# A change to a kernel

A Trainium2 kernel in raw Bass for eight cores. Each change is traced through the code before it is run; then its result is given, and at the end why.

## The kernel

This version passes the check below. Parts that the changes do not touch are left out, as marked.

~~~python
from contextlib import ExitStack
import numpy as np
import concourse.bass as bass
from concourse import mybir
F32 = mybir.dt.float32
BF16 = mybir.dt.bfloat16
ACT = mybir.ActivationFunctionType
ALU = mybir.AluOpType
AX = mybir.AxisListType
NCORES, BATCHES = 8, 2
GROUP = NCORES // BATCHES
P = 128
B, L, D = 1, 1024, 256
T = B * L // P
CT = 4
CH = T // CT
CW = CT * P
# ... lines 18 to 23 left out
H, HD = 16, 16
HG = 4
NG = B * H // HG
OUT6 = 6 * D
ADA_H = 64 * ((int(D * 4.0 * 2 / 3) + 255) // 64)
BANK = 512
MAGIC = 1.5 * 2.0 ** 23
def ranges(items):
    at, out = 0, {}
# ... lines 33 to 40 left out
W0, W0_COLS = ranges([("wi", KD * D), ("wf", KD * D), ("wg", KD * D), ("wo", KD * D),
                      ("up", KD * 2 * HID), ("down", KH * D)])
WL, WL_COLS = ranges([("qkv", KD * 3 * D), ("proj", KD * D), ("up", KD * HID), ("down", KH * D)])
VECS, VEC_LEN = ranges([
# ... lines 45 to 53 left out
LAYER_ROWS = [("L0_ni", "L0_nm2"), ("L1_vb", "L1_vb"), ("L2_vb", "L2_b_fc1"), ("L3_v_b", "L3_mlp_b2")]
# ... lines 55 to 62 left out
PMAX = 8
ROW_LOADS = 16 * (B + 1)
STACKS = 3
# ... lines 66 to 71 stand in the diff
WIDE_AT = 2 * KD * L + 2 * T * D
AHEAD_AT = RAW_AT - CT * (D + 24)
FIRST_WEIGHTED_AT = 3 * T * D
class Count:
    def __init__(self, sem):
        self.sem, self.base = sem, 0
    def upto(self, n):
        return self.sem, self.base + n
class Counts:
# ... lines 81 to 87 left out
    def close(self, **reached):
        for n, k in reached.items():
            self._all[n].base += k
class Chain:
    def __init__(self, count):
        self.sem, self.n = count.sem, 0
    def mark(self, ins):
        ins.then_inc(self.sem, 1)
        self.n += 1
    def settle(self, eng):
        eng.wait_ge(self.sem, self.n)
    def link(self, eng, ins):
        self.mark(ins)
        self.settle(eng)
class Memory:
    pass
def keep_warm(nc, m, bank, n):
    for _ in range(n):
        nc.tensor.transpose(m.ps[:, bank * BANK:bank * BANK + P], m.ident[:, :], m.ident[:, :])
def load_table(nc, m, act, function):
    m.act_chain.link(act, nc.scalar.activation(m.first_act[:, :], m.ones[:, 0:1], function))
def over_tiles(row, tiles=CT):
    return row.unsqueeze(1).to_broadcast([row.shape[0], tiles, row.shape[-1]])
class Arena:
    def __init__(self, whole):
        self.whole, self.at = whole, 0
    def f32(self, *shape):
        return self._take(shape, F32)
    def bf16(self, *shape):
        return self._take(shape, BF16)
    def _take(self, shape, dt):
# ... lines 119 to 127 left out
        if len(shape) > 1:
            names = " ".join(f"d{i}" for i in range(len(shape)))
            ap = ap.rearrange(f"p ({names}) -> p {names}", **{f"d{i}": s for i, s in enumerate(shape)})
        return ap
def condition(nc, m, S, io):
    c_in, c_later_in, na0_in, small_in, x_in, flags_in, rows_in = S("c_in", "c_later_in", "na0_in", "small_in", "x_in", "flags_in", "rows_in")
    ident_ready, ones_ready, row_step, cols_ready, c_quant, c_turned = S(
# ... lines 135 to 141 stand in the diff
    small_w_in = S(*(f"ada_in_{n}" for n in SMALL))
    wa4_in = S(*(f"wa4_in{j}" for j in range(pieces + 1)))
    raw_in = dict(zip(W0, S(*(f"raw_in{i}" for i in range(len(W0))))))
    dve_chain = m.dve_chain
    a = Arena(m.arena)
    n_small = ADA["wa4"][0]
    w_small = a.f32(n_small)
    w_big = a.f32(ADA["wa4"][1])
# ... lines 150 to 164 left out
    spare = [m.w[:, n_small:n_small + piece], m.w[:, W0["wo"][0]:W0["wo"][0] + piece], m.w[:, W0["wo"][0] + piece:W0["wo"][0] + 2 * piece]]
# ... lines 166 to 175 left out
        at, n = VECS[name]
        return io["vecs"][at:at + n].partition_broadcast(B)
    def part(name):
        at, n = ADA[name]
# ... lines 180 to 208 left out
    with nc.Block() as block:
        @block.sync
        def _(sp):
            sp.dma_start(row_a[0:B, 0:D], io["c"]).then_inc(c_in.sem, 16)
            sp.dma_start(na0, vec("L0_na0")).then_inc(na0_in.sem, 16)
            def small_weight(i):
                at, n = ADA[SMALL[i]]
                sp.dma_start(w_small[:, at:at + n], io["ada_w"][:, at:at + n]).then_inc(small_w_in[i].sem, 16)
# ... lines 217 to 225 left out
            for i in range(pieces):
                if i == 0:
                    sp.dma_start(m.X[:, :, :], io["x"].rearrange("b (t p) d -> p (b t) d", p=P)).then_inc(x_in.sem, 16)
                at = n_small + i * piece
                if i < LAST:
                    sp.dma_start(big[i], io["ada_w"][:, at:at + piece]).then_inc(wa4_in[i].sem, 16)
                    continue
# ... lines 233 to 247 stand in the diff
            sp.wait_ge(*flags_in.upto(16))
        @block.gpsimd
        def _(pool):
# ... lines 251 to 267 left out
            pool.wait_ge(*bias_in.upto(16))
            scale_bias = halves(ba4)[:, :, 1, :]
            pool.tensor_scalar(scale_bias, scale_bias, 1.0, None, ALU.add).then_inc(shift_ready.sem, 1)
        @block.scalar
        def _(act):
            def weight_sum(i):
                w, t = part(SMALL[i])
                act.wait_ge(*small_w_in[i].upto(16))
                nc.scalar.activation(t, w, ACT.Abs, accum_out=absums[:, i:i + 1]).then_inc(absum.sem, 1)
            def small_signs(i):
                w, t = part(SMALL[i])
                act.wait_ge(*shifted.upto(i + 1))
                nc.scalar.activation(t, w, ACT.Sign, bias=m.unshift[:, :]).then_inc(ternary.sem, 1)
            def big_sum(at, arrived, j, cols):
                act.wait_ge(*arrived.upto(16))
                act.wait_ge(*absum.upto(len(SMALL) + at))
                nc.scalar.activation(junk_big[:, 0:cols.stop - cols.start], big[j][:, cols], ACT.Abs,
                                     accum_out=absums[:, 8 + at:9 + at]).then_inc(absum.sem, 1)
            def big_signs(i):
                act.wait_ge(*shifted.upto(len(SMALL) + i + 1))
                if i == 0:
                    act.wait_ge(*row_step.upto(STEPS["wa3", "product"] + 1))
                if i >= 3:
                    act.wait_ge(*ternary.upto(len(SMALL) + i - 2))
                nc.scalar.activation(big_t[i], big[i], ACT.Sign, bias=m.unshift[:, :]).then_inc(ternary.sem, 1)
            def squares(tag):
                k, src, tmp = ADA_IN_OUT[tag][0], INS[tag], OUTS[tag]
                begin(act, tag, "squares")
                nc.scalar.activation(tmp[0:B, 0:k], src[0:B, 0:k], ACT.Square, accum_out=st[0:B, 0:1]).then_inc(row_step.sem, 1)
# ... lines 297 to 321 left out
            big_sum(1, wa4_in[1], 1, slice(0, piece))
# ... lines 323 to 325 left out
            big_sum(2, wa4_in[2], 2, slice(0, piece))
            ints("wa3")
            act.wait_ge(*c_turned.upto(1))
            nc.scalar.activation(m.cond_ints, m.ps[:, C_TURN:C_TURN + KD], ACT.Copy, bias=-MAGIC).then_inc(cols_ready.sem, 1)
            big_sum(3, wa4_in[3], 3, slice(0, piece))
# ... lines 331 to 336 stand in the diff
                act.wait_ge(*w_shifted.upto(i + 1))
                nc.scalar.activation(w, raw, ACT.Sign, bias=m.unshift[:, :])
        @block.tensor
        def _(pe):
            pe.wait_ge(*ones_ready.upto(3))
            pe.wait_ge(*ident_ready.upto(2))
            def sums(cols, lo, hi, done):
                nc.tensor.matmul(m.ps[:, SUMS:SUMS + hi - lo], m.ones[:, :], cols[:, lo:hi], start=True, stop=True).then_inc(done.sem, 1)
# ... lines 345 to 349 left out
            def product(tag):
                k_in, n_out = ADA_IN_OUT[tag]
                begin(pe, tag, "product")
                kb = k_in // P
                pe.wait_ge(*ternary.upto(WIDX[tag] + 1))
                for c0 in range(0, n_out, BANK):
                    for k in range(kb):
                        cw_ = min(BANK, n_out - c0)
                        w = part(tag)[1][:, k * n_out + c0:k * n_out + c0 + cw_]
                        mm = nc.tensor.matmul(m.ps[0:B, c0:c0 + cw_], xT_u[:, k, :], w, start=(k == 0), stop=(k == kb - 1))
                mm.then_inc(row_step.sem, 1)
            def columns_product(tag):
                k_in, n_out = ADA_IN_OUT[tag]
                begin(pe, tag, "product")
                pe.wait_ge(*ternary.upto(WIDX[tag] + 1))
# ... lines 365 to 382 left out
            def params_product():
                begin(pe, "wa4", "product")
                last_ks = (2 * LAST, 2 * LAST + 1)
                for i in range(LAST):
# ... lines 387 to 389 left out
                    if i == LAST - 1:
                        pe.wait_ge(*w_absum.upto(len(W0_GATES)))
                        nc.tensor.matmul(m.ps[:, W_SUMS:W_SUMS + len(W0_GATES)], m.ones[:, :], w_absums[:, 0:len(W0_GATES)],
                                         start=True, stop=True).then_inc(w_sums_mm.sem, 1)
                        pe.wait_ge(*sides.upto(2))
                        piece_product([minus[:, n:n + 1] for n in range(2)], below)
                    pe.wait_ge(*ternary.upto(len(SMALL) + i + 1))
                    mm = piece_product([xT_u[:, k, 0:1] for k in (2 * i, 2 * i + 1)], big_t[i], first=(i == 0), last=(i == LAST - 1))
                mm.then_inc(row_step.sem, 1)
            pe.wait_ge(*absum.upto(1))
# ... lines 400 to 402 left out
            pe.wait_ge(*absum.upto(2))
# ... lines 404 to 407 left out
            pe.wait_ge(*absum.upto(4))
# ... lines 409 to 419 left out
            pe.wait_ge(*absum.upto(len(SMALL) + pieces + 1))
            pe.wait_ge(*dve_absum.upto(1))
# ... lines 422 to 425 left out
        def _(dve):
            mark, settle, link = dve_chain.mark, lambda: dve_chain.settle(dve), lambda i: dve_chain.link(dve, i)
            def weight_scales(lo, hi):
                dve.wait_ge(*scales_mm.upto({0: 1, 1: 2, 2: 3}[lo]))
                for i in range(lo, hi):
                    k, n = ADA_IN_OUT[SMALL[i]]
                    mark(nc.vector.tensor_scalar(wmean[:, i:i + 1], m.ps[:, SUMS + i - lo:SUMS + i - lo + 1],
                                                 1.0 / (k * n), 1e-5, ALU.mult, ALU.max))
                settle()
                nc.vector.reciprocal(wscale[:, lo:hi], wmean[:, lo:hi]).then_inc(scales.sem, 1)
            def small_shift(i):
                w, _ = part(SMALL[i])
                dve.wait_ge(*scales.upto(min(i + 1, 3)))
                nc.vector.tensor_scalar(w, w, wscale[:, i:i + 1], MAGIC, ALU.mult, ALU.add).then_inc(shifted.sem, 1)
# ... lines 440 to 445 stand in the diff
                x = INS[tag][0:B, 0:k_in]
                begin(dve, tag, "mean")
# ... lines 448 to 452 left out
                nc.vector.tensor_reduce(st[0:B, 3:4], x, AX.X, ALU.max, apply_absolute_value=True).then_inc(row_step.sem, 1)
# ... lines 454 to 475 left out
            def weighted_columns():
# ... lines 477 to 485 left out
                nc.vector.tensor_reduce(cst[:, 0:2], col_tmp, AX.X, ALU.add).then_inc(row_step.sem, 1)
# ... lines 487 to 574 left out
            nc.vector.tensor_reduce(absums[:, 8 + pieces + 1:8 + N_SUMS], big[LAST][:, dve_tail], AX.X, ALU.add,
                                    apply_absolute_value=True).then_inc(dve_absum.sem, 1)
# ... lines 577 to 592 left out
            settle()
    S.close(rows_in=16, w_absum=len(W0_GATES), w_sums_mm=1, w_shifted=len(W0_GATES))
class RestWeights:
# ... lines 596 to 602 stand in the diff
        self.shifted_far, = S("w_shifted_far")
        self.parts = [(i, at) for i, name in enumerate(W0_REST) for at in range(0, W0[name][1], self.SUM_COLS)]
        assert list(W0)[3:] == list(W0_REST)
# ... lines 606 to 620 stand in the diff
        mm.then_inc(self.sums_mm.sem, 1)
    def weight_scales(self, dve, bank):
        ch, mean = self.m.dve_chain, self.m.wmean
        dve.wait_ge(*self.sums_mm.upto(1))
        for i, name in enumerate(W0_REST):
            ch.mark(self.nc.vector.tensor_scalar(mean[:, 3 + i:4 + i], self.m.ps[:, bank + i:bank + i + 1], 1.0 / (P * W0[name][1]), 1e-5,
                                                 ALU.mult, ALU.max))
        ch.settle(dve)
# ... lines 629 to 636 stand in the diff
    def shift_near(self, act):
        act.wait_ge(*self.scales.upto(1))
        for name, part, of in self.NEAR:
            i, w = W0_REST.index(name), self.raw(name)[:, self.piece(name, part, of)]
            self.nc.scalar.activation(w, w, ACT.Copy, scale=self.scale[:, i:i + 1], bias=MAGIC).then_inc(self.shifted.sem, 1)
    def shift_far(self, pool):
        pool.wait_ge(*self.scales.upto(1))
        for name, part, of in self.FAR:
            i, w = W0_REST.index(name), self.raw(name)[:, self.piece(name, part, of)]
            pool.tensor_scalar(w, w, self.scale[:, i:i + 1], MAGIC, ALU.mult, ALU.add).then_inc(self.shifted_far.sem, 1)
    def signs(self, act, name, part, of):
        if (name, part, of) in self.NEAR:
            act.wait_ge(*self.shifted.upto(self.NEAR.index((name, part, of)) + 1))
        else:
            act.wait_ge(*self.shifted_far.upto(self.FAR.index((name, part, of)) + 1))
        piece = self.piece(name, part, of)
        at = W0[name][0]
# ... lines 654 to 660 stand in the diff
        self.nc, self.m, self.io = nc, m, io
        self.sv = a.f32(VEC_LEN - SMALL_FIRST)[0:B, :]
        assert a.at <= AHEAD_AT
        self.cw = a.f32(COND_COLS)
        two = lambda ap: ap.rearrange("b (i d) -> b i d", i=2)
        at = B * PMAX * D
        self.shift_1, self.scale_1 = (two(m.prow[0:B, at + i * 2 * D:at + (i + 1) * 2 * D]) for i in range(2))
        self.small = a.f32(16)
        spare = m.w[:, W0_COLS:]
# ... lines 670 to 674 left out
        at, n = COND[name]
        cols = n // KD
# ... lines 677 to 689 left out
        at, n = COND[f"ada{i + 1}"]
        return self.cw[:, at:at + n], self.ada_t[:, i * n:(i + 1) * n]
    def magnitudes(self, act):
        act.wait_ge(*self.w_in.upto(16))
        for i in range(2):
            w = self.ada(i)[0]
            self.nc.scalar.activation(self.junk, w, ACT.Abs, accum_out=self.small[:, i:i + 1]).then_inc(self.absum.sem, 1)
            act.wait_ge(*self.absum.upto(i + 1))
    def sums(self, pe, bank):
        pe.wait_ge(*self.absum.upto(2))
        self.nc.tensor.matmul(self.m.ps[:, bank:bank + 2], self.m.ones[:, :], self.small[:, 0:2], start=True, stop=True).then_inc(self.sums_mm.sem, 1)
    def weight_scales(self, dve, bank):
# ... lines 702 to 705 left out
        self.nc.vector.reciprocal(self.small[:, 4:6], self.small[:, 2:4]).then_inc(self.scales.sem, 1)
# ... lines 707 to 717 left out
    def product(self, pe, j, bank):
        name, block = self.PARTS[j]
        if name == "Wt":
            x, cols = self.m.cond_cols[:, 1, :], slice(block * BANK, (block + 1) * BANK)
        else:
            x, cols = self.m.cond_cols[:, 0, :], slice(0, BANK)
        if name.startswith("ada"):
            pe.wait_ge(*self.ternary.upto(int(name[-1])))
            x = self.m.cond_ints
        out = self.m.ps[0:B, bank:bank + BANK]
        if not name.startswith("ada"):
            if j == 0:
                pe.wait_ge(*self.v_in.upto(16))
            bias = self.v("L1_bt" if name == "Wt" else f"L3_{name}_b")[:, block * BANK:(block + 1) * BANK]
            self.nc.tensor.matmul(out, self.m.ones[0:1, 0:B], bias, start=True, stop=False)
        for k in range(KD):
            mm = self.nc.tensor.matmul(out, x[:, k:k + 1], self.weight(name, k)[:, cols],
                                       start=(k == 0 and name.startswith("ada")), stop=(k == KD - 1))
        mm.then_inc(self.mm.sem, 1)
# ... lines 737 to 746 left out
    def read_row(self, act, j, bank):
        name = self.PARTS[j][0]
        act.wait_ge(*self.mm.upto(j + 1))
        scale = self.small[0:B, 5 + int(name[-1]):6 + int(name[-1])] if name.startswith("ada") else 1.0
        for h, (to, plus) in enumerate(self.targets(j)):
# ... lines 752 to 754 left out
        at, size = VECS[name]
# ... lines 756 to 759 left out
        mark, link = self.m.pool_chain.mark, lambda ins: self.m.pool_chain.link(pool, ins)
# ... lines 761 to 777 left out
    def done(self, pool):
        self.m.pool_chain.settle(pool)
        pool.memset(self.small[0:B, 15:16], 0.0).then_inc(self.step.sem, 1)
    def close(self, S):
        S.close(params_out=16)
# ... lines 783 to 786 left out
    at, n = PARAMS[f"L{layer}"]
# ... lines 788 to 790 left out
def load_weight_rows(sp, m, io, layer, rows_in):
    lo = VECS[LAYER_ROWS[layer][0]][0]
    hi = sum(VECS[LAYER_ROWS[layer][1]])
    sp.dma_start(m.srow[:, 0:hi - lo], io["vecs"][lo:hi].partition_broadcast(P)).then_inc(rows_in.sem, 16)
def raw_weights(m):
    return m.arena[:, RAW_AT:RAW_AT + WL_COLS]
def load_next_layer(sp, m, io, S, layer):
    film_in, = S("film_in")
    at = PARAMS[f"L{layer}"][0]
# ... lines 800 to 802 left out
    raw, raw_in = raw_weights(m), S(*(f"next_in_{n}" for n in WL))
    for name, done in zip(WL, raw_in):
        at, n = WL[name]
        sp.dma_start(raw[:, at:at + n], io[f"w{layer}"][:, at:at + n]).then_inc(done.sem, 16)
def hgrn_gates(nc, m, S, g, io):
    var_ready, rstd_ready, film_ready, weighted, quant_ready, turned, ints_ready, gates_mm, gates_read = S(
        "var_ready", "rstd_ready", "film_ready", "weighted", "quant_ready", "turned", "ints_ready", "gates_mm", "gates_read")
    a = Arena(m.arena)
    g.i, g.f, g.g = a.f32(T, D), a.f32(T, D), a.f32(T, D)
    u_of, mx = a.f32(2, 3, CT, D), a.f32(2, CT, D)
    ints = a.bf16(2, 3, KD, CW)
    bn, mv, ve, rstd = a.f32(2, CT, 6), a.f32(2, CT, 2), a.f32(2, CT), a.f32(2, CT)
    am, rec, cq = a.f32(2, 3, CT), a.f32(2, 3, CT), a.f32(2, 3, CT)
    dq, omf = a.f32(CH, 3, CT), a.f32(2, CT, D)
# ... lines 817 to 834 stand in the diff
    norm = [m.srow[:, w * D:(w + 1) * D] for w in range(3)]
    with nc.Block() as block:
        @block.sync
        def _(sp):
            later.load(sp)
        @block.vector
        def _(dve):
            mark, settle, link = ch.mark, lambda: ch.settle(dve), lambda i: ch.link(dve, i)
            for c in range(CH):
# ... lines 844 to 857 left out
                for t in tiles:
                    mark(nc.vector.bn_stats(bn[:, p, t, :], mx[:, p, t, :]))
                settle()
                for t in tiles:
                    mark(nc.vector.bn_aggr(mv[:, p, t, :], bn[:, p, t, :]))
                settle()
# ... lines 864 to 882 stand in the diff
                link(nc.vector.tensor_tensor(am[:, p, :, :], am[:, p, :, :], r3, ALU.mult))
                link(nc.vector.tensor_scalar(am[:, p, :, :], am[:, p, :, :], 1e-5, None, ALU.max))
                link(nc.vector.reciprocal(rec[:, p, :, :], am[:, p, :, :]))
                for w in range(3):
                    mark(nc.vector.tensor_scalar(dq[:, c, w, :], am[:, p, w, :], m.wmean[:, w:w + 1], None, ALU.mult))
# ... lines 888 to 895 left out
            later.weight_scales(dve, REST_SUMS)
            for c in range(CH):
# ... lines 898 to 923 stand in the diff
        def _(pe):
            def turn(c):
# ... lines 926 to 937 left out
            def gates(c):
                p = c % 2
                pe.wait_ge(*ints_ready.upto(6 * (c + 1)))
                if c:
                    pe.wait_ge(*gates_read.upto(3 * CT * c))
                    pe.wait_ge(*later.scales.upto(1))
# ... lines 944 to 950 left out
            def later_rows(js):
                for j in js:
# ... lines 953 to 968 stand in the diff
            def integers(c):
                for n in range(6):
# ... lines 971 to 973 left out
                    bank = fill_bank(("rows", 6 * c + n))
                    nc.scalar.activation(ints[:, c % 2, n // 2, n % 2, :], m.ps[:, bank:bank + CW], ACT.Copy,
                                         bias=-MAGIC).then_inc(ints_ready.sem, 1)
            def later_reads(js):
                for j in js:
# ... lines 979 to 988 stand in the diff
                    for t in range(CT):
                        act.wait_ge(*gates_mm.upto(CT * c + (t if w < 2 else t // 2 * 2 + 1) + 1))
                        at = t * BANK + w * D if w < 2 else CT * BANK + t * D
                        nc.scalar.activation(out[:, c * CT + t, :], m.ps[:, at:at + D], func,
# ... lines 993 to 1001 stand in the diff
    return later
def hgrn_scan(nc, m, S, g, later):
# ... lines 1004 to 1008 left out
    a.at = 3 * T * D
# ... lines 1010 to 1014 left out
    a.at = RAW_AT
    att = a.f32(2, CT, D)
    bn, mv, ve, rstd = a.f32(2, CT, 6), a.f32(2, CT, 2), a.f32(2, CT), a.f32(2, CT)
    am, rec, cq, dq = a.f32(2, CT), a.f32(2, CT), a.f32(2, CT), a.f32(2, CT)
# ... lines 1019 to 1022 left out
    wo = m.w[:, at_wo:at_wo + KD * D].rearrange("p (k n) -> p k n", k=KD)
# ... lines 1024 to 1164 left out
    S.close(chan_mm=4 * CH, chan_ready=4 * CH, scanned=KD * CH, back_mm=CH, normed=CH, var_ready=2 * CH,
            rstd_ready=2 * CH, quant_ready=CH, turned=2 * CH, ints_ready=2 * CH, out_mm=T, out_ready=T - CT, added=CH - 1)
    later.close(S)
def turn_chunk(nc, m, pe, src, c, rows_there, turned, read, tiles=CT):
# ... lines 1169 to 1189 left out
        at = 2 * BANK + t * D
# ... lines 1191 to 1194 left out
def rows_read(nc, m, act, att, c, out_mm, out_ready, added, dq=None):
    if c >= 2:
        act.wait_ge(*added.upto(c - 1))
    for t in range(CT):
        act.wait_ge(*out_mm.upto(CT * c + t // 2 * 2 + 2))
        at = 2 * BANK + t * D
        scale = 1.0 if dq is None else dq[:, c % 2, t:t + 1]
# ... lines 1202 to 1205 left out
    at = VECS[{2: "L2_b_proj", 3: "L3_proj_b"}[layer]][0] - VECS[LAYER_ROWS[layer][0]][0]
# ... lines 1207 to 1236 left out
def ternary_mlp(nc, m, S, io, layer):
# ... lines 1238 to 1245 left out
        at, n = table[name]
# ... lines 1247 to 1253 left out
        at = VECS["L2_vb"][0]
# ... lines 1255 to 1265 left out
    am, rec, cq = a.f32(2, CT), a.f32(2, CT), a.f32(2, CT)
# ... lines 1267 to 1271 left out
    film_ready, row_ss, weighted, rstd2_ready, hid_scale = S("film_ready", "row_ss", "weighted", "rstd2_ready", "hid_scale")
# ... lines 1273 to 1285 left out
    w_high, raw_in, biased = S("w_high", "next_in_qkv", "biased")
# ... lines 1287 to 1291 left out
    with nc.Block() as block:
# ... lines 1293 to 1296 left out
        def _(dve):
# ... lines 1298 to 1312 left out
            def row_film(c):
# ... lines 1314 to 1319 left out
                scale, shift = m.param(b, scale_row), m.param(b, shift_row)
# ... lines 1321 to 1355 left out
            def hidden_row(i):
                c, t, p = i // CT, i % CT, i % 2
                scale = dq[:, c % 2, t:t + 1]
# ... lines 1359 to 1636 left out
    S.close(w_high=1, next_in_qkv=16, hid_scale=T, film_ready=CH - 1, row_ss=CT * n_norm, weighted=CH - 1, rstd2_ready=n_norm, var_ready=CH - 1, rstd_ready=CH - 1, quant_ready=CH - 1, turned=2 * CH,
            ints_ready=2 * CH + 2 * T, up_mm=n_up * T,
            gate_ready=T, hid_ready=T if gated else 0, hid_var=T if gated else 0, hid_rstd=T if gated else 0,
            hid_normed=T if gated else 0, hid_quant=T, hid_turned=2 * T, out_mm=T, out_ready=T, added=pool_rows, pre_ready=0 if gated else T,
            biased=0 if gated else CH)
# ... lines 1642 to 1648 left out
    S.close(stored=16)
def dense_rows(nc, m, dve, ch, c, p, hf, bn, mv, ve, rstd, var_ready, rstd_there, eps, scale, shift, centred, x=None):
# ... lines 1651 to 1654 left out
    mark, settle, link = ch.mark, lambda: ch.settle(dve), lambda i: ch.link(dve, i)
# ... lines 1656 to 1692 left out
        a.at = AHEAD_AT
        self.rows, self.dq = a.f32(1, CT, D), a.f32(2, CT)
        self.bn, self.mv = a.f32(1, CT, 6), a.f32(1, CT, 2)
        self.ve, self.rstd, self.am, self.rec, self.cq, self.ss, self.rstd2 = (a.f32(1, CT) for _ in range(7))
# ... lines 1697 to 1753 left out
        link = lambda i: ch.link(dve, i)
        am, rec, cq, rstd2 = self.am[:, 0, :], self.rec[:, 0, :], self.cq[:, 0, :], self.rstd2[:, 0, :]
        dve.wait_ge(*self.weighted_ready.upto(1))
        link(nc.vector.tensor_reduce(am, self.weighted, AX.X, ALU.max, apply_absolute_value=True))
# ... lines 1758 to 1776 left out
    def close(self, S):
        S.close(**{f"{self.kind}_{n}": 1 for n in ("var", "rstd", "ready")})
        if self.layer == 0:
            S.close(**{f"{self.kind}_{n}": 1 for n in ("weighted", "rstd2", "quant")}, **{f"{self.kind}_squares": CT})
# ... lines 1781 to 1796 left out
        at, n = WL[name]
# ... lines 1798 to 1814 left out
    a.at = T * D
    qf = a.f32(4, CW)
    a.at = 2 * T * D + STACK_WORDS
# ... lines 1818 to 1823 left out
    am, rec, cq = a.f32(2, CT), a.f32(2, CT), a.f32(2, CT)
# ... lines 1825 to 1830 left out
    at, n = WL["qkv"]
# ... lines 1832 to 1839 left out
                sp.dma_start(m.cols[:, :], io["cols"]).then_inc(cols_in.sem, 16)
# ... lines 1841 to 2025 left out
    S.close(var_ready=CH - 1, rstd_ready=CH - 1, film_ready=CH - 1, turned=2 * CH, high_ready=2 * CH, low_ready=2 * CH if dense else 0, qk_mm=4 * CH,
            qk_high=4 * CH, qk_low=4 * CH, v_mm=2 * CH, v_ready=T, dq_mm=0 if dense else CH, dq_ready=0 if dense else CH,
            scaled=0 if dense else 4 * CH, qk_out0=32 * CH, qk_out1=32 * CH, cols_in=16 if layer == 1 else 0,
            rows_in=ROW_LOADS, film_in=16 * B)
# ... lines 2030 to 2055 left out
        a.at = 2 * T * D
# ... lines 2057 to 2060 left out
        self.io = io
    def load(self, sp, i):
        b, hg, _ = place(2 * i)
        cols = slice(b * L, (b + 1) * L)
# ... lines 2065 to 2067 left out
        cols = slice(c * HALF, (c + 1) * HALF)
        self._keys(sp, 0, place(0)[1], cols, cols, self.first_in)
    def load_first_queries(self, sp, c):
        cols = slice(c * HALF, (c + 1) * HALF)
        self._queries(sp, 0, place(0)[1], cols, cols, self.arrived[0] if c else self.first_in)
    def _rows(self, half, blk, hg, odd, cols):
        rows = self.io["qk"][half, blk + hg // 2, 64 * (hg % 2):64 * (hg % 2) + 64, cols]
# ... lines 2075 to 2088 left out
def attention(nc, m, S, io, layer):
# ... lines 2090 to 2114 left out
    scale = HD ** -0.5
# ... lines 2116 to 2129 left out
    done, last_turn = 0, steps
    for step in fills:
        upto = min(FIRST_UNITS + STEP_UNITS * (step + 1) + AHEAD_UNITS, units)
# ... lines 2133 to 2141 left out
        done = max(done, upto)
# ... lines 2143 to 2162 left out
    with nc.Block() as block:
# ... lines 2164 to 2208 left out
        def _(pe):
# ... lines 2210 to 2296 left out
            tiles, pair = list(early), 0
            for what in FIRST_FILLS:
# ... lines 2299 to 2301 left out
                else:
                    x = tiles.pop(0)
# ... lines 2304 to 2310 stand in the diff
                    warm_halves(*(HALF,) * WARM_TURN)
                fill(x)
# ... lines 2313 to 2334 left out
        def _(dve):
            def tile_max(x):
# ... lines 2337 to 2342 left out
                if h == 0:
                    dve.wait_ge(*pair_read.upto(u // 2 + 1))
                    more = above[:, u // 2, u % 2, :]
                    nc.vector.tensor_tensor_reduce(more, m.ps[:, bank:bank + BANK], more, 1.0, LOWEST, ALU.add, ALU.max,
                                                   accum_out=maxes[:, 0, col, 0:1]).then_inc(maxed.sem, 1)
                    return
                nc.vector.tensor_reduce(maxes[:, h % 2, col, half:half + 1], m.ps[:, bank:bank + BANK], AX.X, ALU.max).then_inc(maxed.sem, 1)
# ... lines 2350 to 2353 left out
            def negate(h):
# ... lines 2355 to 2357 left out
                nc.vector.tensor_reduce(neg[:, h % 2, :], maxes[:, h % 2, :, :] if h else maxes[:, 0, :, 0:1], AX.X, ALU.max, negate=True).then_inc(neg_ready.sem, 1)
# ... lines 2359 to 2434 left out
    loads = [len([i for i in range(NG) if i % STACKS == s]) for s in range(STACKS)]
    S.close(s_mm=units, maxed=units, pair_mm=FIRST_PAIRS, pair_read=FIRST_PAIRS, negated=1, neg_ready=NH, max_turned=NH, max_read=NH, st_mm=2 * steps,
            exped=2 * steps, pv_mm=steps, ot_ready=NH, o_turned=NH, normed=NH, v_copied=NG, preset=2, ones_set=2,
            row_in0=rows_of(NH - 2), row_in1=rows_of(NH - 1), w_high=len(high_pieces),
            **{f"next_in_{n}": 16 for n in LATER if layer == 1},
            first_in=16 * 3 * LOADS // 2, **{f"stack_in{s}": loaded(s, n) for s, n in enumerate(loads)})
def quantize_outputs(nc, m, dve, c):
    mark, link = m.dve_chain.mark, lambda i: m.dve_chain.link(dve, i)
    o, u = m.o[:, c * CT:(c + 1) * CT, :], m.v[:, c * CT:(c + 1) * CT, :]
    am, scale, dq = (m.out_scales[:, i, c, :] for i in range(3))
    link(nc.vector.tensor_reduce(am, o, AX.X, ALU.max, apply_absolute_value=True))
# ... lines 2446 to 2453 left out
def projection(nc, m, S, layer):
# ... lines 2455 to 2457 left out
    at, n = WL["proj"]
    w = [m.w[:, h * WL_COLS + at:h * WL_COLS + at + n].rearrange("p (k n) -> p k n", k=KD) for h in range(2 if dense else 1)]
    a = Arena(m.arena)
    a.at = 2 * T * D
    high, low, product = a.bf16(2, KD, CW), a.bf16(2, KD, CW), a.f32(T, D)
# ... lines 2463 to 2466 left out
    with nc.Block() as block:
# ... lines 2468 to 2516 left out
        def _(act):
# ... lines 2518 to 2526 left out
            for t in range(0 if dense else CT, 0 if dense else T):
                act.wait_ge(*out_mm.upto(t // 2 * 2 + 2))
                at = out_bank(t // CT, t % CT)
                done = nc.scalar.activation(product[:, t, :], m.ps[:, at:at + D], ACT.Copy,
                                            scale=m.out_scales[:, 2, t // CT, t % CT:t % CT + 1])
# ... lines 2532 to 2565 left out
    S.close(turned=2 * CH, high_ready=2 * CH, low_ready=2 * CH if dense else 0, quant_ready=0 if dense else CH - AHEAD, out_mm=T, scaled_out=(T if dense else T - CT) // 2)
def dense_mlp(nc, m, S, io, layer):
# ... lines 2568 to 2580 left out
        at, n = WL[name]
# ... lines 2582 to 2586 left out
        eps, rows, gate, bias = 1e-5, (4, 5), 6, lambda b: m.param(b, 7)
    else:
        at = VECS["L3_mlp_b2"][0] - VECS[LAYER_ROWS[3][0]][0]
        eps, rows, gate, bias = 1e-6, (2, 3), None, lambda b: m.srow[:, at:at + D]
    UP_BANKS, OUT_BANKS = 3, (3, 4, 6, 7)
    prepares = layer == 1
    w_absum, w_sums_mm, w_scales, w_scaled = S("w_absum", "w_sums_mm", "w_scales", "w_shifted")
    raw, raw_in = raw_weights(m), S(*(f"next_in_{n}" for n in WL))
# ... lines 2595 to 2598 left out
    with nc.Block() as block:
# ... lines 2600 to 2694 left out
        def _(pe):
            def turn(c):
                turn_chunk(nc, m, pe, hf[:, c % 2] if c else first.rows[:, 0], c, first.of(c, film_ready), turned, low_ready)
            def up(c):
# ... lines 2699 to 2707 left out
            def down(c):
# ... lines 2709 to 2729 left out
        def _(act):
# ... lines 2731 to 2744 left out
            def weight_sums(which):
                for i in which:
# ... lines 2747 to 2749 left out
                    nc.scalar.activation(junk[:, 0:raw_parts[i].shape[1]], raw_parts[i], ACT.Abs,
                                         accum_out=absums[:, i:i + 1]).then_inc(w_absum.sem, 1)
# ... lines 2752 to 2765 left out
    S.close(var_ready=CH - 1, rstd_ready=CH - 1, film_ready=CH - 1, turned=2 * CH, high_ready=2 * CH, low_ready=2 * CH, up_mm=KH * CH,
            gelu_ready=KH * CH, hid_high=KH * CH, hid_low=KH * CH, out_mm=T, out_ready=T - CT, gated=CT, biased=CH)
    if prepares:
        S.close(w_absum=n_w, w_sums_mm=1, w_scales=1, w_shifted=n_w, **{f"next_in_{n}": 16 for n in WL})
def wide_rows(nc, m, S, io):
# ... lines 2771 to 2780 left out
    a.at = WIDE_AT + OT * D
# ... lines 2782 to 2787 left out
    raw, raw_in = raw_weights(m), dict(zip(WL, S(*(f"next_in_{n}" for n in WL))))
    def part(name, h=0):
        at, n = WL[name]
        return m.w[:, h * WL_COLS + at:h * WL_COLS + at + n]
    def raw_part(name):
        at, n = WL[name]
# ... lines 2794 to 2930 left out
    S.close(var_ready=CH, rstd_ready=CH, film_ready=CH, turned=KD * n, high_ready=KD * n, low_ready=KD * n, qk_mm=KD * n,
            qk_high=KD * n, qk_low=KD * n, v_mm=2 * CH, v_ready=CT // 2 * CH, v_halved=CH - 1, rows_in=ROW_LOADS, film_in=16 * B, w_high=len(LATER),
            **{f"next_in_{n}": 16 for n in LATER})
def wide_attention(nc, m, S, layer):
# ... lines 2935 to 2945 left out
    scale = D ** -0.5
# ... lines 2947 to 3081 left out
def own_mlp(nc, m, S):
# ... lines 3083 to 3104 left out
    with nc.Block() as block:
# ... lines 3106 to 3118 left out
        def _(pool):
            pool.tensor_tensor(m.own, m.own, over_tiles(b2, OT), ALU.add).then_inc(biased.sem, 1)
# ... lines 3121 to 3132 left out
        def _(pe):
            def up(j):
# ... lines 3135 to 3139 left out
            def down(j):
# ... lines 3141 to 3157 left out
    S.close(turned=KD, high_ready=KD, low_ready=KD, up_mm=KH, gelu_ready=KH, hid_high=KH, hid_low=KH, out_mm=OT, biased=1)
def four_layers(nc, io):
    with ExitStack() as ctx:
        m = Memory()
        def sb(name, shape, dt=F32):
            return ctx.enter_context(nc.sbuf_tensor(name, shape, dt))
        m.X = sb("X", [P, T, D])
        m.own_flags = sb("own_flags", [P, GROUP])
# ... lines 3166 to 3171 stand in the diff
        m.film = sb("film", [P, B, 2, D])
        m.prow = sb("prow", [P, max(B * PMAX * D, 2 * OUT6 + 3 * D)])
        m.srow = sb("srow", [P, 6 * D + HID])
        m.cols = sb("cols", [P, COL_N])
        cond_cols, cond_ints, cond_max = sb("cond_cols", [P, 2 * KD]), sb("cond_ints", [P, KD], BF16), sb("cond_max", [B, 1])
        m.cond_cols = cond_cols[:, :].rearrange("p (i k) -> p i k", i=2)
        m.cond_ints, m.cond_max = cond_ints[:, :], cond_max[:, :]
        m.wmean = sb("wmean", [P, 8])
# ... lines 3180 to 3262 left out
~~~

## The check

Each version is built for the chip and then run in the instruction-level simulator with its race detector on. The run must end, and the outputs must be finite and agree with the reference within bounds. A version can fail by a data race, a semaphore race, a deadlock, NaN or inf, wrong values, a read of memory that it has not written, or a refusal by the build. The simulator fills memory that was never written with NaN and refuses most reads of bytes that still belong to an earlier tile.

## Change 1, to the kernel above

~~~diff
--- before.py
+++ after.py
@@ -66,6 +66,7 @@
 STACK_WORDS = STACKS * HG // 2 * L
 ARENA = 33600
 RAW_AT = ARENA - WL_COLS
+EARLY_PARTS = 2
 W0_GATES = ("wi", "wf", "wg")
 W0_REST = ("wo", "up", "down")
 W0_RAW = {"wo": 0, "up": KD * D, "wi": 9 * KD * D, "wf": 10 * KD * D, "wg": 11 * KD * D, "down": 3 * T * D}
@@ -135,7 +136,7 @@
         "ident_ready", "ones_ready", "row_step", "cols_ready", "c_quant", "c_turned")
     absum, scales_mm, scales, shifted, ternary, sides = S("absum", "scales_mm", "scales", "ada_shifted", "ternary", "sides")
     w_absum, w_sums_mm, w_shifted, x_var = S("w_absum", "w_sums_mm", "w_shifted", "x_var")
-    dve_absum, bias_in, shift_ready = S("dve_absum", "bias_in", "shift_ready")
+    dve_absum, bias_in, shift_ready, early_sums = S("dve_absum", "bias_in", "shift_ready", "early_sums")
     SMALL = ["wa0", "wa1", "wa2", "wa3"]
     piece = 2 * OUT6
     pieces = ADA["wa4"][1] // piece
@@ -233,15 +234,18 @@
                 sp.dma_start(big[i][:, 0:tail.start], io["ada_w"][:, at:at + tail.start]).then_inc(wa4_in[LAST].sem, 16)
                 sp.dma_start(big[i][:, tail], io["ada_w"][:, at + tail.start:at + piece]).then_inc(wa4_in[pieces].sem, 16)
             sp.wait_ge(*ternary.upto(len(SMALL)))
+            def raw_weight(name, lo, hi):
+                at = W0[name][0]
+                sp.dma_start(w_small[:, W0_RAW[name] + lo:W0_RAW[name] + hi], io["w0"][:, at + lo:at + hi]).then_inc(raw_in[name].sem, 16)
+            raw_weight("wo", 0, W0["wo"][1])
+            raw_weight("up", 0, W0["up"][1] // 2)
             for name in W0_GATES:
-                at, n = W0[name]
-                sp.dma_start(w_small[:, W0_RAW[name]:W0_RAW[name] + n], io["w0"][:, at:at + n]).then_inc(raw_in[name].sem, 16)
+                raw_weight(name, 0, W0[name][1])
             at, n = VECS["L0_ba4"]
             sp.dma_start(ba4, io["vecs"][at:at + n].partition_broadcast(P)).then_inc(bias_in.sem, 16)
             sp.dma_start(m.own_flags[:, :], io["own"]).then_inc(flags_in.sem, 16)
-            for name in W0_REST:
-                at, n = W0[name]
-                sp.dma_start(w_small[:, W0_RAW[name]:W0_RAW[name] + n], io["w0"][:, at:at + n]).then_inc(raw_in[name].sem, 16)
+            raw_weight("up", W0["up"][1] // 2, W0["up"][1])
+            raw_weight("down", 0, W0["down"][1])
             sp.wait_ge(*row_step.upto(STEPS["wa3", "squares"] + 1))
             load_weight_rows(sp, m, io, 0, rows_in)
             sp.wait_ge(*rows_in.upto(16))
@@ -331,6 +335,11 @@
             big_sum(4, wa4_in[4], 4, slice(0, piece))
             big_sum(5, wa4_in[LAST], LAST, slice(0, tail.start))
             big_sum(6, wa4_in[pieces], LAST, act_tail)
+            for n, (name, cols) in enumerate((("wo", W0["wo"][1]), ("up", W0["up"][1] // 2))):
+                act.wait_ge(*raw_in[name].upto(16))
+                nc.scalar.activation(spare[1][:, 0:cols], w_small[:, W0_RAW[name]:W0_RAW[name] + cols], ACT.Abs,
+                                     accum_out=m.rest_sums[:, n:n + 1]).then_inc(early_sums.sem, 1)
+                act.wait_ge(*early_sums.upto(n + 1))
             for i in range(LAST):
                 big_signs(i)
             for i, (raw, w) in enumerate(gate_w):
@@ -440,6 +449,7 @@
             def big_shift(i):
                 nc.vector.tensor_scalar(big[i], big[i], wscale[:, 4:5], MAGIC, ALU.mult, ALU.add).then_inc(shifted.sem, 1)
             def side(to, bound, compare):
+                dve.wait_ge(*early_sums.upto(EARLY_PARTS))
                 nc.vector.tensor_scalar(to, big[LAST], wscale[:, 4:5], bound, ALU.mult, compare).then_inc(sides.sem, 1)
             def before_product(tag):
                 k_in = ADA_IN_OUT[tag][0]
@@ -596,7 +606,7 @@
     SUM_COLS = 4 * KD * D
     def __init__(self, nc, m, S, a, junk):
         self.nc, self.m, self.junk = nc, m, junk
-        self.small, self.scale = a.f32(8), a.f32(4)
+        self.small, self.scale = m.rest_sums, a.f32(4)
         self.raw_in = dict(zip(W0, S(*(f"raw_in{i}" for i in range(len(W0))))))
         self.absum, self.sums_mm, self.scales, self.shifted, self.ternary = S(
             "w_absum", "w_sums_mm", "w_scales", "w_shifted", "rest_ternary")
@@ -606,15 +616,18 @@
     def raw(self, name):
         at, n = W0_RAW[name], W0[name][1]
         return self.m.arena[:, at:at + n]
+    @staticmethod
+    def loads(i):
+        return 16 * (2 if W0_REST[i] == "up" else 1)
     def magnitudes(self, act):
-        for n, (i, at) in enumerate(self.parts):
-            act.wait_ge(*self.raw_in[W0_REST[i]].upto(16))
-            act.wait_ge(*self.absum.upto(n))
+        for n, (i, at) in list(enumerate(self.parts))[EARLY_PARTS:]:
+            act.wait_ge(*self.raw_in[W0_REST[i]].upto(self.loads(i)))
+            act.wait_ge(*self.absum.upto(n - EARLY_PARTS))
             w = self.raw(W0_REST[i])
             w = w[:, at:min(at + self.SUM_COLS, w.shape[1])]
             self.nc.scalar.activation(self.junk[:, 0:w.shape[1]], w, ACT.Abs, accum_out=self.small[:, n:n + 1]).then_inc(self.absum.sem, 1)
     def sums(self, pe, bank):
-        pe.wait_ge(*self.absum.upto(len(self.parts)))
+        pe.wait_ge(*self.absum.upto(len(self.parts) - EARLY_PARTS))
         for n, (i, at) in enumerate(self.parts):
             mm = self.nc.tensor.matmul(self.m.ps[:, bank + i:bank + i + 1], self.m.ones[:, :], self.small[:, n:n + 1],
                                        start=(at == 0), stop=(n + 1 == len(self.parts) or self.parts[n + 1][1] == 0))
@@ -629,8 +642,8 @@
         self.nc.vector.reciprocal(self.scale[:, 0:3], mean[:, 3:6]).then_inc(self.scales.sem, 1)
         dve.wait_ge(*self.scales.upto(1))
         ch.mark(self.nc.vector.tensor_scalar(mean[:, 3:6], mean[:, 3:6], 1.0 / 127, None, ALU.mult))
-    NEAR = [("wo", 0, 1), ("up", 0, 2)]
-    FAR = [("up", 1, 2), ("down", 0, 1)]
+    NEAR = [("wo", 0, 1), ("up", 0, 1)]
+    FAR = [("down", 0, 1)]
     def piece(self, name, part, of):
         n = W0[name][1] // of
         return slice(part * n, (part + 1) * n)
@@ -654,7 +667,7 @@
         self.nc.scalar.activation(self.m.w[:, at + piece.start:at + piece.stop], self.raw(name)[:, piece], ACT.Sign,
                                   bias=self.m.unshift[:, :]).then_inc(self.ternary.sem, 1)
     def close(self, S):
-        S.close(w_absum=len(self.parts), w_sums_mm=1, w_scales=1, w_shifted=len(self.NEAR), w_shifted_far=len(self.FAR))
+        S.close(w_absum=len(self.parts) - EARLY_PARTS, w_sums_mm=1, w_scales=1, w_shifted=len(self.NEAR), w_shifted_far=len(self.FAR))
 class LaterParams:
     PARTS = [("Wt", 0), ("Wt", 1), ("Wt", 2), ("film1", 0), ("film2", 0), ("ada1", 0), ("ada2", 0)]
     def __init__(self, nc, m, S, io, a):
@@ -817,18 +830,25 @@
     rest = RestWeights(nc, m, S, a, ints[:, 1].rearrange("p w k n -> p (w k n)"))
     later = LaterParams(nc, m, S, io, a)
     ch = m.dve_chain
-    BESIDE = 2
+    BESIDE, BEFORE = 2, 4
     REST_SUMS = 5 * BANK
     FILLS = [("rows", n) for n in range(6)] + [("row", j) for j in range(BESIDE)]
-    FILLS += [("rows", n) for n in range(6, 12)] + [("row", j) for j in range(BESIDE, 7)]
+    FILLS += [("rows", n) for n in range(6, 12)] + [("row", j) for j in range(BEFORE, 7)]
     slot_of = {x: n for n, x in enumerate(FILLS)}
     def fill_bank(x):
+        if x[0] == "row" and BESIDE <= x[1] < BEFORE:
+            return (x[1] - BESIDE) * BANK
         return (6 + slot_of[x] % 2) * BANK
     def wait_free(eng, x):
         n = slot_of[x] - 2
         if n >= 0:
             what, j = FILLS[n]
             eng.wait_ge(*{"rows": ints_ready, "row": later.read}[what].upto(j + 1))
+    ORDER = [(0, 1, 2), (2, 0, 1)]
+    POOLED = [(1, 2), (2,)]
+    assert CH == len(ORDER)
+    def pooled_before(c):
+        return len([w for n in range(c) for w in POOLED[n]])
     def rows_of(c):
         return u_of[:, 1 - c % 2]
     w3 = m.w[:, 0:3 * KD * D].rearrange("p (w k n) -> p w k n", w=3, k=KD)
@@ -864,19 +884,18 @@
                 link(nc.vector.tensor_tensor(rec[:, p, 0, :], mv[:, p, :, 0], mv[:, p, :, 0], ALU.mult))
                 nc.vector.scalar_tensor_tensor(ve[:, p, :], rec[:, p, 0, :], 1e-8, mv[:, p, :, 1], ALU.add,
                                                ALU.add).then_inc(var_ready.sem, 1)
-                if c == 1:
-                    dve.wait_ge(*rest.ternary.upto(4))
                 if c >= 2:
                     dve.wait_ge(*turned.upto(6 * (c - 1)))
-                link(nc.vector.tensor_tensor(u[:, 0, :, :], mx[:, p, :, :], over_tiles(norm[0]), ALU.mult))
-                for w in range(3):
-                    if w == 2 and c == 0:
+                for w in ORDER[c]:
+                    if w in POOLED[c]:
+                        dve.wait_ge(*weighted.upto(pooled_before(c) + POOLED[c].index(w) + 1))
+                    else:
+                        if c == 1:
+                            dve.wait_ge(*rest.ternary.upto(3))
+                        link(nc.vector.tensor_tensor(u[:, w, :, :], mx[:, p, :, :], over_tiles(norm[w]), ALU.mult))
+                    mark(nc.vector.tensor_reduce(am[:, p, w, :], u[:, w, :, :], AX.X, ALU.max, apply_absolute_value=True))
+                    if w == 0 and c == 0:
                         rest.weight_scales(dve, REST_SUMS)
-                    if w == 2 and c:
-                        link(nc.vector.tensor_tensor(u[:, 2, :, :], mx[:, p, :, :], over_tiles(norm[2]), ALU.mult))
-                    elif w:
-                        dve.wait_ge(*weighted.upto(2 * c + w))
-                    mark(nc.vector.tensor_reduce(am[:, p, w, :], u[:, w, :, :], AX.X, ALU.max, apply_absolute_value=True))
                 settle()
                 dve.wait_ge(*rstd_ready.upto(c + 1))
                 r3 = over_tiles(rstd[:, p, :], 3)
@@ -898,26 +917,26 @@
                 if c == CH - 1:
                     later.to_ternary(dve)
                 tiles = slice(c * CT, (c + 1) * CT)
-                dve.wait_ge(*gates_read.upto(3 * CT * (c + 1)))
+                dve.wait_ge(*gates_read.upto(3 * CT * c + (CT if c else 3 * CT)))
                 link(nc.vector.tensor_scalar(omf[:, c % 2, :, :], g.f[:, tiles, :], -1.0, 1.0, ALU.mult, ALU.add))
+                dve.wait_ge(*gates_read.upto(3 * CT * c + (2 * CT if c else 3 * CT)))
                 mark(nc.vector.tensor_tensor(g.i[:, tiles, :], g.i[:, tiles, :], omf[:, c % 2, :, :], ALU.mult))
                 settle()
         @block.gpsimd
         def _(pool):
             def weigh(c, w):
                 pool.wait_ge(*film_ready.upto(c + 1))
-                if c == 1:
-                    pool.wait_ge(*rest.ternary.upto(4))
                 if c >= 2:
                     pool.wait_ge(*turned.upto(6 * (c - 1)))
                 pool.tensor_tensor(rows_of(c)[:, w, :, :], mx[:, c % 2, :, :], over_tiles(norm[w]), ALU.mult).then_inc(weighted.sem, 1)
             for c in range(CH):
                 p = c % 2
-                weigh(c, 1)
+                weigh(c, POOLED[c][0])
                 pool.wait_ge(*var_ready.upto(c + 1))
                 pool.tensor_tensor(rstd[:, p, :], ve[:, p, :], m.neghalf[:, 0:CT], ALU.pow).then_inc(rstd_ready.sem, 1)
+                for w in POOLED[c][1:]:
+                    weigh(c, w)
                 if c == 0:
-                    weigh(c, 2)
                     rest.shift_far(pool)
             later.scaling(pool)
         @block.tensor
@@ -953,16 +972,20 @@
                     wait_free(pe, ("row", j))
                     later.product(pe, j, fill_bank(("row", j)))
             rest.sums(pe, REST_SUMS)
+            keep_warm(nc, m, 4, 20)
             turn(0)
             pe.wait_ge(*rest.scales.upto(1))
             gates(0)
             pe.wait_ge(*later.w_in.upto(16))
             later_rows(range(BESIDE))
             pe.wait_ge(*gates_read.upto(3 * CT))
+            for j in range(BESIDE, BEFORE):
+                later.product(pe, j, fill_bank(("row", j)))
             later.sums(pe, REST_SUMS)
             turn(1)
+            pe.wait_ge(*later.read.upto(BEFORE))
             gates(1)
-            later_rows(range(BESIDE, 7))
+            later_rows(range(BEFORE, 7))
         @block.scalar
         def _(act):
             load_table(nc, m, act, ACT.Abs)
@@ -979,10 +1002,10 @@
                     later.read_row(act, j, fill_bank(("row", j)))
             rest.magnitudes(act)
             rest.shift_near(act)
-            for piece in rest.NEAR + rest.FAR[0:1]:
+            for piece in rest.NEAR:
                 rest.signs(act, *piece)
             integers(0)
-            rest.signs(act, *rest.FAR[1])
+            rest.signs(act, *rest.FAR[0])
             gate_order = [(0, ACT.Silu, g.i), (2, ACT.Silu, g.g), (1, ACT.Sigmoid, g.f)]
             for c in range(CH):
                 for w, func, out in gate_order if c % 2 == 0 else gate_order[2:] + gate_order[0:2]:
@@ -993,9 +1016,9 @@
                                              scale=dq[:, c, w, t:t + 1]).then_inc(gates_read.sem, 1)
                 if c + 1 < CH:
                     later.magnitudes(act)
-                    later_reads(range(BESIDE))
+                    later_reads(range(BEFORE))
                     integers(c + 1)
-            later_reads(range(BESIDE, 7))
+            later_reads(range(BEFORE, 7))
     S.close(var_ready=CH, rstd_ready=CH, quant_ready=3 * CH, turned=6 * CH, ints_ready=6 * CH, gates_mm=T,
             gates_read=3 * T, film_ready=CH, weighted=CH + 1)
     rest.close(S)
@@ -2304,7 +2327,7 @@
                     fill(x)
                     if pair == FIRST_PAIRS:
                         warm_halves(HALF, HALF // 2)
-                    elif x[1] % 2 == 0:
+                    else:
                         warm_half(0, PV_BANK, HALF)
             for x in tiles:
                 if x[0] == "turn":
@@ -3166,6 +3189,7 @@
         m.ident = sb("ident", [P, P])
         m.ones = sb("ones", [P, P])
         m.first_act = sb("first_act", [P, 1])
+        m.rest_sums = sb("rest_sums", [P, 4])
         m.neghalf = sb("neghalf", [P, 32])
         m.unshift = sb("unshift", [P, 1])
         m.w = sb("w", [P, 2 * WL_COLS], BF16)
~~~

### Trace

1. The diff, hunk by hunk.
- `EARLY_PARTS = 2`, plus a new semaphore `early_sums`.
- SP in `condition`: `wo` and the first half of `up` load before the gates. The second half of `up` and `down` load after the flags. Both `up` loads increment `raw_in["up"]`.
- ACT in `condition`: two Abs sums into `m.rest_sums[:, 0:2]`, with junk in `spare[1]`.
- DVE `side` waits for `early_sums` 2.
- `RestWeights`: `small` becomes `m.rest_sums`, `magnitudes` skips two parts, and `loads(i)` is 32 for `up`. NEAR becomes `wo` and whole `up`; FAR becomes `down`. The closes follow.
- `hgrn_gates`: rows 2 and 3 go to banks 0 and 1, with `ORDER` and `POOLED`. The ternary wait becomes 3 and moves, `gates_read` waits are split, `keep_warm` uses bank 4, and the read ranges change.
- Attention: more `warm_half` calls into `PV_BANK`.
- A new SBUF tensor `rest_sums` of [P, 4], 16 bytes per partition.

2. Sizes. T = 8, D = 256 and CT = 4. `KD * D` is the `wo` width; with KD = 2 (D/P) it is 512. `W0_RAW` places `up` at 512 and `wi` at 4608, which leaves 4096 columns for `up`. The half is 2048, equal to `SUM_COLS = 4 * KD * D`. The parts are therefore `wo`, `up` at 0, `up` at 2048 and `down`. The four columns of `rest_sums` fit them, and early parts 0 and 1 cover exactly what the two new activations sum. All four columns are written before `rest.sums` reads them.

3. Does the junk in `spare[1]` collide? Each `spare` piece is `2 * OUT6` = 3072 columns; the widest junk is 2048. The second write follows `act.wait_ge(*early_sums.upto(n + 1))`, so the two ACT writes are ordered. A DVE write by `side` follows `early_sums.upto(EARLY_PARTS)`. Later `big_signs` on ACT also follow the waits. Earlier uses of `spare[1]` stand on lines left out.

4. Can the new ACT wait deadlock? SP issues the `wo` and `up` loads after `ternary.upto(len(SMALL))`, which ACT's small signs supply. ACT passes `ints("wa3")`, and hence the work around the third small product, before the new block; the calls of `small_signs` are left out. DVE waits for `early_sums`, but the new ACT block waits only for DMAs and for its own `early_sums` increments. No cycle is visible.

5. What can satisfy the early `up` wait? SP runs `raw_weight("up", 0, W0["up"][1] // 2)`, then three gate loads, the bias and the flags, then `raw_weight("up", W0["up"][1] // 2, W0["up"][1])`. Both calls end in `.then_inc(raw_in[name].sem, 16)` with the same name. ACT runs `act.wait_ge(*raw_in[name].upto(16))` and then reads `w_small[:, 512:2560]`.

6. Is anything between the two `up` loads that holds the second until ACT has passed its wait? SP's last wait before them is `sp.wait_ge(*ternary.upto(len(SMALL)))`, and the next, on `row_step`, comes after `down`. None stands between them, and `early_sums` is never waited on by SP. Both DMAs can be in flight together, with 32 increments possible against a threshold of 16.

7. Does the common SP queue order them? The Trainium skill's page "DMA: Bandwidth & Descriptors" says that it does not. A DMA's 16 is made of separate engines' increments. Two DMAs in flight on one semaphore can fill a wait meant for the first, and completion is not FIFO per issuing engine. With 10 increments from the first half and 6 from the second, the wait for 16 passes while some columns of 512..2559 are still in flight. The four 512-column and smaller transfers in between narrow the window but order nothing. The wait can be met by different increments; on a bad interleaving the same gap also leaves the Abs read unordered against the first load's writes.

8. Is the later wait sound? `loads` gives 32 for `up`, the sum of both loads, so `magnitudes` is correct there. `rows_in` shows the contrast: `load_weight_rows` is followed by `sp.wait_ge(*rows_in.upto(16))`. The `up` fault belongs to the early wait alone.

9. Rest weights in the gates. `rest_ternary` receives 2 NEAR signs and 1 FAR sign, so `upto(3)` is reachable. `shift_near` increments `w_shifted` twice and `shift_far` increments its semaphore once, matching the closes by `len`. `absum` counts 2 remaining parts, matching `len(self.parts) - EARLY_PARTS`.

10. Pool lost the ternary wait for chunk 1. `rows_of(1)` is `u_of[:, 0]`, starting at arena word 6144. The raw `down` occupies 6144..8191, which is w = 0 and w = 1. Pool now writes only w = 2, at 8192..9215. DVE writes w = 0 and 1 under `rest.ternary.upto(3)`. No overlap.

11. `weighted`: POOLED gives two increments at c = 0 and one at c = 1, total 3 = CH + 1. DVE waits 1, 2, then `pooled_before(1) + 0 + 1` = 3. These close.

12. Banks. Gates use banks 0..3 for w < 2 and 4..5 for w = 2. Rows 2 and 3 write banks 0 and 1 after `gates_read.upto(12)`, when chunk 0 is fully read. `gates(1)` follows `later.read.upto(BEFORE)`. ACT reads rows 0..3 before `integers(1)`, so no cycle appears: PE has issued rows 0..3 before that wait. `keep_warm` in bank 4 precedes `gates(0)` on the same engine, and `rest.sums` uses bank 5.

13. The split `gates_read` waits: for c = 1 ACT reads f, i, g in that order, so 12 + 4 covers f and 12 + 8 covers i. For c = 0 both wait for 12. These close. The additional `warm_half` writes go to `PV_BANK`, and the lines around its first real use are left out.

14. Weighing: the shared `raw_in["up"]` with threshold 16 is met early, inside `condition`, and no wait separates the second increment from the first wait. It is an ambiguity of the semaphore on every schedule, whether or not the values suffer on one run. The remaining arithmetic closes where visible. The expected outcome is a semaphore race on `raw_in["up"]`; a plain data race on the early `up` read ranks second.

Verdict before the run: it fails with a semaphore race (chance of passing: 14 in 100).

### Result

The version failed with a semaphore race.

~~~text
SemaphoreRace: Activation (I-172) waits for semaphore $146 raw_in4 >= 16, which can be met by SP (I-68) (incremented it to 16) and also by SP (I-74) (incremented it to 32): on hardware the wait may pass after either.
~~~

## Trying a fix

Step 6 found it: `raw_in["up"]` is `raw_in4`, SP's I-68 and I-74 are the two `up` loads, and Activation's I-172 is the early wait for 16. SP must see the first 16 before issuing I-74; that keeps the later threshold of 32.

~~~diff
--- before.py
+++ after.py
@@ -245,4 +245,5 @@
             sp.dma_start(ba4, io["vecs"][at:at + n].partition_broadcast(P)).then_inc(bias_in.sem, 16)
             sp.dma_start(m.own_flags[:, :], io["own"]).then_inc(flags_in.sem, 16)
+            sp.wait_ge(*raw_in["up"].upto(16))
             raw_weight("up", W0["up"][1] // 2, W0["up"][1])
             raw_weight("down", 0, W0["down"][1])
~~~

The second load's increments now come after the 16 that the early wait counts, so only the first load can meet that wait, and 32 still needs both. SP waits only for a DMA that it has already issued, so no cycle arises, and no semaphore or space is added. The risk is a second fault hidden by the first, in the early junk in `spare[1]`, the moved rows or the extra warm-up writes, whose neighbours are partly left out. Chance of passing: 77 in 100.

The patched version passed the check.

The run confirms that the SP wait removes the semaphore race and that no other fault shows in the simulator; the patched version was not run on a chip. The patch cures the fault, at the cost of the overlap of the two `up` loads; `down` and the row load wait too. "SP must see the first 16" is too strong: a separate semaphore for the second half would also do.

## Why change 1 failed

The message reports that the wait for 16 can be met after either `up` load's increment. The deciding rule is that, where a wait counts a DMA's increment, an increment which it does not count must be ordered after the wait or after the increments that it counts; here the second load's was ordered after neither. The Trainium skill's page "DMA: Bandwidth & Descriptors" gives the hardware reason. Before the change each key of `W0` had one load, so a wait for 16 on its semaphore counted one DMA. On a chip, early engine completions of the second load could fill the count, so the sum could read stale columns and give a wrong scale (not run).

The trace in hindsight. The verdict was right. Step 7 decided it, with step 6 showing that no SP wait separates the two loads. Step 7 miscounts "The four 512-column and smaller transfers in between": `W0_GATES` names three gates of `KD * D` columns each, so there are three 512-column gate loads, then the bias and the flags, five transfers; the bias's width is not printed. Its split of 10 and 6 increments is an illustration, not run. Steps 3, 4 and 13 rested in part on left-out lines, step 2 on KD = 2 and on `HID`, and step 10 on the width of `down`; the lines that set these are left out. Step 14's second-ranked outcome, a data race on the early read, was not reported; the SP wait in the patched version removes its ground too.

To carry over. When a change splits one load into two DMAs and adds a wait for the first part alone, check whether both increment the same semaphore and whether anything holds back the second until that wait has passed or the first part's increments have all arrived.
